# SBUF placement of the matmul operand buffers and the small RMS statistics, with a smaller DMA scratch

A Trainium2 kernel in raw Bass, reviewed for correctness before it was run.

## The reference

~~~python
import numpy as np
import jax
import jax.numpy as jnp
def _softmax(x, axis=-1):
    return jax.nn.softmax(x, axis=axis)
def _gelu(x):
    return jax.nn.gelu(x, approximate=True)
def _silu(x):
    return jax.nn.silu(x)
def _sigmoid(x):
    return jax.nn.sigmoid(x)
def _layernorm(x, axis=-1, eps=1e-05):
    m = jnp.mean(x, axis=axis, keepdims=True)
    v = jnp.var(x, axis=axis, keepdims=True)
    return (x - m) / jnp.sqrt(v + eps)
def _scatter_add(tgt, idx, src, axis=0):
    return tgt.at[idx].add(src)
def _segment_sum(src, seg, n):
    return jax.ops.segment_sum(src, seg, n)
kernel_name = 'mk_decoder_preln_d1_seqx_r8_41138e'
def setup_inputs(seed: int=0):
    np.random.seed(seed)
    _w = jnp.asarray
    def _rec_inputs():
        import jax
        import jax.numpy as jnp
        _rk = jax.random.key(seed)
        x = -0.0003929 + 0.9999 * jax.random.normal(jax.random.fold_in(_rk, 1), (32, 64, 512), jnp.float32)
        _lenS = 64 - jax.random.randint(jax.random.fold_in(_rk, 7), (32,), 0, max(1, 64 // 4) + 1, jnp.int32)
        _lenS2 = 64 - jax.random.randint(jax.random.fold_in(_rk, 8), (32,), 0, max(1, 64 // 4) + 1, jnp.int32)
        _ctx_1024P = jax.random.normal(jax.random.fold_in(_rk, 11), (32, 16, 128), jnp.float32)
        _ctx_1024c = jax.random.dirichlet(jax.random.fold_in(_rk, 511), 0.3 * jnp.ones((16,), jnp.float32), (32, 64))
        _ctx_1024t = jnp.einsum('bsk,bkd->bsd', _ctx_1024c, _ctx_1024P)
        _ctx_1024t = _ctx_1024t * jax.lax.rsqrt(jnp.mean(jnp.square(_ctx_1024t)) + 1e-12) * 0.953939
        ctx_1024 = -1.39393e-06 + 0.999914 * (_ctx_1024t + 0.3 * jax.random.normal(jax.random.fold_in(_rk, 611), (32, 64, 128), jnp.float32))
        _validS = jnp.arange(64)[None, :] < _lenS[:, None]
        _validS2 = jnp.arange(64)[None, :] < _lenS2[:, None]
        _causal = jnp.tril(jnp.ones((64, 64), dtype=bool))
        mask_SxS2_ff0 = jnp.where(jnp.ones((64, 64), dtype=bool), 0.0, -1000000000.0).astype(jnp.float32)
        return (x, ctx_1024, mask_SxS2_ff0)
    x, ctx_1024, mask_SxS2_ff0 = _rec_inputs()
    def _L0_attn_setup():
        import jax, jax.numpy as jnp
        import numpy as np
        B_, L_, HID = (1, 256, 512)
        H, P, N, G, K, CS = (128, 64, 128, 8, 4, 32)
        INTER = H * P
        CONV = INTER + 2 * G * N
        PROJ = INTER + CONV + H
        GS = INTER // G
        EPS = 1e-05
        def _ssd(x, A, Bm, Cm, Dp, dt, dt_bias):
            b, l = x.shape[:2]
            nc = l // CS
            dt = jax.nn.softplus(dt + dt_bias)
            dt = jnp.clip(dt, 0.0, None)
            dA = dt * A
            rep = H // G
            Bh = jnp.repeat(Bm, rep, axis=2)
            Ch = jnp.repeat(Cm, rep, axis=2)
            xc = x.reshape(b, nc, CS, H, P)
            Bc = Bh.reshape(b, nc, CS, H, N)
            Cc = Ch.reshape(b, nc, CS, H, N)
            dtc = dt.reshape(b, nc, CS, H)
            cum = jnp.cumsum(dA.reshape(b, nc, CS, H), axis=2)
            Ldec = jnp.exp(cum[:, :, :, None, :] - cum[:, :, None, :, :])
            mask = jnp.tril(jnp.ones((CS, CS), bool))
            Ldec = jnp.where(mask[None, None, :, :, None], Ldec, 0.0)
            scores = jnp.einsum('bcihn,bcjhn->bcijh', Cc, Bc) * Ldec * dtc[:, :, None, :, :]
            y_intra = jnp.einsum('bcijh,bcjhp->bcihp', scores, xc)
            dlast = jnp.exp(cum[:, :, -1:, :] - cum)
            states = jnp.einsum('bcjh,bcjhn,bcjhp->bchpn', dtc * dlast, Bc, xc)
            cdec = jnp.exp(cum[:, :, -1, :])
            def step(s, inp):
                st, dc = inp
                return (dc[:, :, None, None] * s + st, s)
            s0 = jnp.zeros((b, H, P, N), x.dtype)
            _, prev = jax.lax.scan(step, s0, (jnp.moveaxis(states, 1, 0), jnp.moveaxis(cdec, 1, 0)))
            prev = jnp.moveaxis(prev, 0, 1)
            y_inter = jnp.einsum('bcihn,bchpn->bcihp', Cc * jnp.exp(cum)[..., None], prev)
            y = (y_intra + y_inter).reshape(b, l, H, P) + Dp[None, None, :, None] * x
            return y
        key = jax.random.key(seed)
        ks = jax.random.split(key, 5)
        s = 0.02
        return {'input_states': jax.random.normal(ks[0], (B_, L_, HID), jnp.float32), 'in_proj_w': jax.random.normal(ks[1], (PROJ, HID), jnp.float32) * s, 'conv_w': jax.random.normal(ks[2], (CONV, 1, K), jnp.float32) * 0.2, 'conv_b': jnp.zeros((CONV,), jnp.float32), 'dt_bias': jnp.ones((H,), jnp.float32), 'A_log': jnp.log(jnp.arange(1, H + 1, dtype=jnp.float32)), 'D': jnp.ones((H,), jnp.float32), 'norm_w': jnp.ones((INTER,), jnp.float32), 'out_w': jax.random.normal(ks[3], (HID, INTER), jnp.float32) * s}
    _L0_attn_all = _L0_attn_setup()
    _L0_attn_in = {k: v for k, v in _L0_attn_all.items() if k in ('in_proj_w', 'conv_w', 'conv_b', 'dt_bias', 'A_log', 'D', 'norm_w', 'out_w')}
    del _L0_attn_all
    def _L0_xattn_setup():
        import math
        import jax, jax.numpy as jnp
        import numpy as np
        N_HEADS = 32
        N_KV_HEADS = 8
        N_REP = N_HEADS // N_KV_HEADS
        HEAD_DIM = 512 // N_HEADS
        key = jax.random.key(seed)
        kq, kk, kv = jax.random.split(key, 3)
        B, S, T = (2, 256, 256)
        q = jax.random.normal(kq, (B, S, N_HEADS * HEAD_DIM), dtype=jnp.float32)
        k = jax.random.normal(kk, (B, T, N_KV_HEADS * HEAD_DIM), dtype=jnp.float32)
        v = jax.random.normal(kv, (B, T, N_KV_HEADS * HEAD_DIM), dtype=jnp.float32)
        mask = jnp.zeros((S, T), dtype=jnp.float32)
        return {'q': q, 'k': k, 'v': v, 'start_pos': 0, 'mask': mask}
    _L0_xattn_all = _L0_xattn_setup()
    _L0_xattn_in = {k: v for k, v in _L0_xattn_all.items() if k in ()}
    del _L0_xattn_all
    def _L0_ffn_setup():
        import jax, jax.numpy as jnp
        import numpy as np
        LORA_R = 16
        SCALE = 16.0 / np.sqrt(16.0)
        NUM_EXPERTS = 4
        TOP_K = 2
        IN_F = 512
        OUT_F = 512
        key = jax.random.key(seed)
        k_x, k_a, k_b, k_r = jax.random.split(key, 4)
        x = jax.random.normal(k_x, (2, 256, IN_F), dtype=jnp.float32)
        A = jax.random.normal(k_a, (NUM_EXPERTS, LORA_R, IN_F), dtype=jnp.float32) * (1.0 / np.sqrt(IN_F))
        B = jax.random.normal(k_b, (NUM_EXPERTS, OUT_F, LORA_R), dtype=jnp.float32) * 0.02
        Wr = jax.random.normal(k_r, (NUM_EXPERTS, IN_F), dtype=jnp.float32) * 0.02
        return {'x': x, 'A': A, 'B': B, 'Wr': Wr}
    _L0_ffn_all = _L0_ffn_setup()
    _L0_ffn_in = {k: v for k, v in _L0_ffn_all.items() if k in ('A', 'B', 'Wr')}
    del _L0_ffn_all
    return {'x': x, 'ctx_1024': ctx_1024, 'mask_SxS2_ff0': mask_SxS2_ff0, 'L0_attn_in_proj_w': _L0_attn_in['in_proj_w'], 'L0_attn_conv_w': _L0_attn_in['conv_w'], 'L0_attn_conv_b': _L0_attn_in['conv_b'], 'L0_attn_dt_bias': _L0_attn_in['dt_bias'], 'L0_attn_A_log': _L0_attn_in['A_log'], 'L0_attn_D': _L0_attn_in['D'], 'L0_attn_norm_w': _L0_attn_in['norm_w'], 'L0_attn_out_w': _L0_attn_in['out_w'], 'L0_ffn_A': _L0_ffn_in['A'], 'L0_ffn_B': _L0_ffn_in['B'], 'L0_ffn_Wr': _L0_ffn_in['Wr']}
def reference(x, ctx_1024, mask_SxS2_ff0, L0_attn_in_proj_w, L0_attn_conv_w, L0_attn_conv_b, L0_attn_dt_bias, L0_attn_A_log, L0_attn_D, L0_attn_norm_w, L0_attn_out_w, L0_ffn_A, L0_ffn_B, L0_ffn_Wr):
    import jax
    import jax.numpy as jnp
    def _L0_attn_ref(input_states, in_proj_w, conv_w, conv_b, dt_bias, A_log, D, norm_w, out_w):
        import jax, jax.numpy as jnp
        import numpy as np
        B_, L_, HID = (1, 256, 512)
        H, P, N, G, K, CS = (128, 64, 128, 8, 4, 32)
        INTER = H * P
        CONV = INTER + 2 * G * N
        PROJ = INTER + CONV + H
        GS = INTER // G
        EPS = 1e-05
        def _ssd(x, A, Bm, Cm, Dp, dt, dt_bias):
            b, l = x.shape[:2]
            nc = l // CS
            dt = jax.nn.softplus(dt + dt_bias)
            dt = jnp.clip(dt, 0.0, None)
            dA = dt * A
            rep = H // G
            Bh = jnp.repeat(Bm, rep, axis=2)
            Ch = jnp.repeat(Cm, rep, axis=2)
            xc = x.reshape(b, nc, CS, H, P)
            Bc = Bh.reshape(b, nc, CS, H, N)
            Cc = Ch.reshape(b, nc, CS, H, N)
            dtc = dt.reshape(b, nc, CS, H)
            cum = jnp.cumsum(dA.reshape(b, nc, CS, H), axis=2)
            Ldec = jnp.exp(cum[:, :, :, None, :] - cum[:, :, None, :, :])
            mask = jnp.tril(jnp.ones((CS, CS), bool))
            Ldec = jnp.where(mask[None, None, :, :, None], Ldec, 0.0)
            scores = jnp.einsum('bcihn,bcjhn->bcijh', Cc, Bc) * Ldec * dtc[:, :, None, :, :]
            y_intra = jnp.einsum('bcijh,bcjhp->bcihp', scores, xc)
            dlast = jnp.exp(cum[:, :, -1:, :] - cum)
            states = jnp.einsum('bcjh,bcjhn,bcjhp->bchpn', dtc * dlast, Bc, xc)
            cdec = jnp.exp(cum[:, :, -1, :])
            def step(s, inp):
                st, dc = inp
                return (dc[:, :, None, None] * s + st, s)
            s0 = jnp.zeros((b, H, P, N), x.dtype)
            _, prev = jax.lax.scan(step, s0, (jnp.moveaxis(states, 1, 0), jnp.moveaxis(cdec, 1, 0)))
            prev = jnp.moveaxis(prev, 0, 1)
            y_inter = jnp.einsum('bcihn,bchpn->bcihp', Cc * jnp.exp(cum)[..., None], prev)
            y = (y_intra + y_inter).reshape(b, l, H, P) + Dp[None, None, :, None] * x
            return y
        b, l, _ = input_states.shape
        proj = input_states @ in_proj_w.T
        gate = proj[..., :INTER]
        xBC = proj[..., INTER:INTER + CONV]
        dt = proj[..., INTER + CONV:]
        xin = jnp.moveaxis(xBC, 1, 2)
        conv = jax.lax.conv_general_dilated(xin, conv_w, (1,), [(K - 1, 0)], dimension_numbers=('NCH', 'OIH', 'NCH'), feature_group_count=CONV)
        xBC = jax.nn.silu(jnp.moveaxis(conv, 1, 2) + conv_b)
        hs = xBC[..., :INTER].reshape(b, l, H, P)
        Bm = xBC[..., INTER:INTER + G * N].reshape(b, l, G, N)
        Cm = xBC[..., INTER + G * N:].reshape(b, l, G, N)
        A = -jnp.exp(A_log)
        y = _ssd(hs, A, Bm, Cm, D, dt, dt_bias).reshape(b, l, INTER)
        g = y * jax.nn.silu(gate)
        gg = g.reshape(b, l, G, GS)
        var = jnp.mean(gg * gg, axis=-1, keepdims=True)
        g = (gg * jax.lax.rsqrt(var + EPS)).reshape(b, l, INTER) * norm_w
        return g @ out_w.T
    def _L0_xattn_ref(q, k, v, start_pos, mask):
        import math
        import jax, jax.numpy as jnp
        import numpy as np
        N_HEADS = 32
        N_KV_HEADS = 8
        N_REP = N_HEADS // N_KV_HEADS
        HEAD_DIM = 512 // N_HEADS
        b, s, _ = q.shape
        t = k.shape[1]
        xq = q.reshape(b, s, N_KV_HEADS, N_REP, HEAD_DIM)
        xk = k.reshape(b, t, N_KV_HEADS, HEAD_DIM)
        xv = v.reshape(b, t, N_KV_HEADS, HEAD_DIM)
        scores = jnp.einsum('bsgrd,btgd->bgrst', xq, xk) / math.sqrt(HEAD_DIM)
        scores = scores + mask
        probs = jax.nn.softmax(scores.astype(jnp.float32), axis=-1).astype(q.dtype)
        out = jnp.einsum('bgrst,btgd->bsgrd', probs, xv)
        return out.reshape(b, s, N_HEADS * HEAD_DIM)
    def _L0_ffn_ref(x, A, B, Wr):
        import jax, jax.numpy as jnp
        import numpy as np
        LORA_R = 16
        SCALE = 16.0 / np.sqrt(16.0)
        NUM_EXPERTS = 4
        TOP_K = 2
        IN_F = 512
        OUT_F = 512
        orig_shape = x.shape
        flat = x.reshape(-1, orig_shape[-1])
        logits = flat @ Wr.T
        topk_vals, topk_idx = jax.lax.top_k(logits, TOP_K)
        T = flat.shape[0]
        neg_inf = jnp.finfo(logits.dtype).min
        sparse = jnp.full_like(logits, neg_inf)
        rows = jnp.arange(T)[:, None]
        sparse = sparse.at[rows, topk_idx].set(topk_vals)
        gates = jax.nn.softmax(sparse, axis=-1)
        mid = jnp.einsum('tf,erf->ter', flat, A)
        all_deltas = jnp.einsum('ter,eor->teo', mid, B) * SCALE
        delta = jnp.sum(gates[:, :, None] * all_deltas, axis=1)
        return delta.reshape(*orig_shape[:-1], -1)
    x = x + _L0_attn_ref(_layernorm(x, axis=-1), L0_attn_in_proj_w, L0_attn_conv_w, L0_attn_conv_b, L0_attn_dt_bias, L0_attn_A_log, L0_attn_D, L0_attn_norm_w, L0_attn_out_w)
    x = x + _L0_xattn_ref(_layernorm(x, axis=-1), ctx_1024, ctx_1024, 0, mask_SxS2_ff0)
    x = x + _L0_ffn_ref(_layernorm(x, axis=-1), L0_ffn_A, L0_ffn_B, L0_ffn_Wr)
    return x
_drawn_inputs = setup_inputs
def setup_inputs(seed=0):
    import zlib
    import numpy as np
    out = dict(_drawn_inputs(seed))
    spreads = {'mask_SxS2_ff0': (0.0, 0.8),
     'L0_attn_conv_b': (0.0, 0.1),
     'L0_attn_dt_bias': (1.0, 0.6),
     'L0_attn_D': (1.0, 0.2),
     'L0_attn_norm_w': (1.0, 0.2)}
    factors = {'L0_attn_A_log': 8.0}
    for name, (base, spread) in spreads.items():
        noise = np.random.default_rng([zlib.crc32(name.encode()), seed]).standard_normal(out[name].shape)
        drawn = base * np.exp(spread * noise) if base else spread * noise
        out[name] = jnp.asarray(drawn.astype(out[name].dtype))
    for name, factor in factors.items():
        out[name] = (out[name] * factor).astype(out[name].dtype)
    return out
~~~

## The kernel before

This version passed the check below.

Parts that the change does not touch are left out, as marked.

~~~python
import numpy as np
import concourse.bass as bass
from concourse import mybir
from collections import namedtuple
from contextlib import ExitStack
P = 128
NSEQ, SEQ, HID = 32, 64, 512
TOKENS = NSEQ * SEQ
KT = HID // P
HEADS, HDIM, NSTATE, GROUPS, TAPS = 128, 64, 128, 8, 4
INTER = HEADS * HDIM
HPG = HEADS // GROUPS
CPG = INTER // GROUPS // P
TB = 512
NTB = TOKENS // TB
SPB = TB // SEQ
QT = TB // P
ITERS = NTB * GROUPS
UNITS = 2 + 2 * CPG
CONVS = 2 + CPG
PARAMS = 5 * CONVS + CPG
KV, REP, HD = 8, 4, 16
EXPERTS, RANK = 4, 16
LORA_SCALE = 16.0 / 16.0 ** 0.5
MIDW = EXPERTS * RANK
NTILE = TOKENS // P
ORDER = ["B", "C"] + [f"{kind}{c}" for c in range(CPG) for kind in "XG"]
CONV_ORDER = [u for u in ORDER if u[0] != "G"]
RAW_W, RAW_O = 5, 2
RING_W, RING_O = 6, 4
GATES = 3
SUMS = CPG - 1
def decoder_kernel(nc, x, ctxv, amask, wt, wdt, owt, params, dtb, alog, ffa, ffb,
                   ident, c_mask, c_bd, c_v2, c_eq, out):
    F32, F32R = mybir.dt.float32, mybir.dt.float32r
    ACT, ALU, AX = mybir.ActivationFunctionType, mybir.AluOpType, mybir.AxisListType
    CUM = nc.dram_tensor("cum_scr", [NTB, 2, HEADS, QT, SEQ], F32, kind="Internal").ap()
    WS = nc.dram_tensor("ws_scr", [GROUPS, UNITS, P, 2 * KT * P], F32, kind="Internal").ap()
    OWS = nc.dram_tensor("ows_scr", [GROUPS, CPG, P, 2 * HID], F32, kind="Internal").ap()
    outer = ExitStack()
    with outer:
        def alloc(stack):
            def sb(name, shape, dt=F32, align=None):
                wide = 4 * int(np.prod(shape[1:])) >= 256
                return stack.enter_context(nc.sbuf_tensor(name, shape, dt, align_bytes=align or (64 if wide else 32)))
            return sb
        def sem(name):
            return outer.enter_context(nc.semaphore(name))
        sb = alloc(outer)
        id_sb = sb("id_sb", [P, P])
        half_neg = sb("half_neg", [P, QT])
        ones = sb("ones", [P, 1])
        am = sb("am", [P, SEQ])
        bd = sb("bd", [P, KV // 2])
        v2m = sb("v2m", [P, P])
        eq = sb("eq", [P, EXPERTS * EXPERTS])
        wa = sb("wa", [P, KT, MIDW + EXPERTS])
        cmask = sb("cmask", [P, SEQ])
        cpar = sb("cpar", [P, 5 * CONVS])
        dpar = sb("dpar", [P, CPG])
        dts = sb("dts", [P, QT, HPG])
        msv = sb("msv", [P, QT])
        rms = sb("rms", [P, QT])
        st6 = sb("st6", [P, QT, 6])
        mv = sb("mv", [P, QT, 2])
        ve = sb("ve", [P, QT])
        rstd = sb("rstd", [P, QT])
        spare = sb("spare", [P, 1])
        dtbs = sb("dtbs", [P, 1])
        als = sb("als", [P, 1])
        nega = sb("nega", [P, 3])
        acb = sb("acb", [P, 2, QT, HID], align=2048)
        wb = sb("wb", [MIDW, HID])
        p_in = [outer.enter_context(nc.psum_tensor(f"p_in{b}", [P, 512], F32)) for b in range(2)]
        p_y = outer.enter_context(nc.psum_tensor("p_y", [P, 2, 512], F32))
        p_out = [outer.enter_context(nc.psum_tensor(f"p_out{b}", [P, 512], F32)) for b in range(QT)]
        main = ExitStack()
        sb = alloc(main)
        w_ring = sb("w_ring", [P, RING_W, 2, KT, P], F32R, align=2048)
        loop = ExitStack()
        sb = alloc(loop)
        xnb = [sb(f"xnb{b}", [P, 2, KT, TB], F32R, align=2048) for b in range(2)]
        dtk = sb("dtk", [P, 2, QT, HEADS])
        cumk = sb("cumk", [P, 2, QT, HEADS])
        decay = sb("decay", [P, 2, 8, QT, SEQ])
        b_t = sb("b_t", [P, TB])
        c_t = sb("c_t", [P, TB])
        cv = sb("cv", [P, 2, TB])
        x_t = sb("x_t", [P, 2, TB])
        x_tok = sb("x_tok", [P, 2, QT, P])
        sg = sb("sg", [P, GATES, TB])
        t_y = sb("t_y", [P, 2, TB])
        g_f = sb("g_f", [P, 2, TB])
        o_ring = sb("o_ring", [P, RING_O, 2, HID], F32R, align=2048)
        g_hi = sb("g_hi", [P, 2, TB], F32R, align=2048)
        g_lo = sb("g_lo", [P, 2, TB], F32R, align=2048)
        g_sq = sb("g_sq", [P, 2, TB])
        ss = sb("ss", [P, TB])
        cbt = sb("cbt", [P, QT, SEQ])
        par_all = sb("par_all", [P, GROUPS, PARAMS])
        xt = sb("xt", [P, HID])
        wd = sb("wd", [P, 2, KT, P], F32R)
        dtraw = sb("dtraw", [P, TB])
        d_e = sb("d_e", [P, TB])
        d_s = sb("d_s", [P, TB])
        cum = sb("cum", [P, TB])
        VW = 2 * HD + 2
        TILE_WIDE = (("sc", [2, 2, 2 * KV // 2, SEQ]), ("row", [HID]), ("col", [KT, P]), ("x2s", [HID]))
        TILE_REST = (("p_t", [REP, KV // 2, P]), ("ctx", [P]), ("ctx_t", [P]), ("v2r", [2, P]), ("v2", [2, KV // 2, VW]), ("kbd", [2, KV // 2, SEQ]),
                     ("mid", [MIDW + EXPERTS]), ("midg", [MIDW]), ("m_t", [P]), ("mx", [REP * KV]), ("sm", [REP * KV]), ("rs", [REP * KV]),
                     ("st", [6]), ("mv", [2]), ("ve", [1]), ("rd", [1]), ("nm", [1]), ("nb", [1]), ("pw", [EXPERTS * EXPERTS]), ("pe", [EXPERTS * EXPERTS]),
                     ("rank", [EXPERTS]), ("lmax", [1]), ("gates", [EXPERTS]), ("gsum", [1]))
        Tile = namedtuple("Tile", [name for name, _ in TILE_WIDE + TILE_REST])
        def tile_part(sb, part, tag):
            return {name: sb(f"{name}_{tag}", [MIDW if name == "m_t" else P] + shape) for name, shape in part}
        rest = tile_part(sb, TILE_REST, "l")
        raw = ExitStack()
        sb = alloc(raw)
        raw_w = sb("raw_w", [P, RAW_W, KT * P])
        raw_o = sb("raw_o", [P, RAW_O, HID + 1])
        raw.close()
        wide = ExitStack()
        loop_tile = Tile(**tile_part(alloc(wide), TILE_WIDE, "l"), **rest)
        wide.close()
        loop.close()
        main.close()
        tail = ExitStack()
        sb = alloc(tail)
        tail_tiles = [Tile(**tile_part(sb, TILE_WIDE, q), **tile_part(sb, TILE_REST, q)) for q in range(QT)]
        tail.close()
        const_in = sem("const_in"); const_cp = sem("const_cp"); par_in = sem("par_in")
        x0_in = [sem(f"x0_in{q}") for q in range(QT)]; xt_in = sem("xt_in")
        var_done = sem("var_done"); rstd_done = sem("rstd_done"); xn_done = sem("xn_done")
        xtr_done = sem("xtr_done"); xh_done = sem("xh_done"); xl_done = sem("xl_done")
        dtp_done = sem("dtp_done"); dtr_done = sem("dtr_done")
        wd_in = sem("wd_in"); wdh_done = sem("wdh_done"); wdl_done = sem("wdl_done")
        e_done = sem("e_done"); dtf_done = sem("dtf_done"); dtt_done = sem("dtt_done"); dtk_done = sem("dtk_done")
        cumt_done = sem("cumt_done"); cum_done = sem("cum_done"); cum_st = sem("cum_st")
        raww_in = [sem(f"raww_in{s}") for s in range(RAW_W)]; whi_done = sem("whi_done"); wlo_done = sem("wlo_done")
        rawo_in = [sem(f"rawo_in{s}") for s in range(RAW_O)]; ohi_done = sem("ohi_done"); olo_done = sem("olo_done")
        w_st = [sem(f"w_st{s}") for s in range(RING_W)]; w_ld = [sem(f"w_ld{s}") for s in range(RING_W)]
        o_st = [sem(f"o_st{s}") for s in range(RING_O)]; o_ld = [sem(f"o_ld{s}") for s in range(RING_O)]
        e_in = [sem("e_in0"), sem("e_in1")]; acc_in = [sem("acc_in0"), sem("acc_in1")]
        acc_done = sem("acc_done")
        par_done = sem("par_done"); dpar_done = sem("dpar_done")
        in_done = sem("in_done"); tap0_done = sem("tap0_done"); conv_done = sem("conv_done")
        silu_done = sem("silu_done"); gate_done = sem("gate_done")
        dif_done = sem("dif_done"); clamp_done = sem("clamp_done"); exp_done = sem("exp_done"); cb_done = sem("cb_done"); cbt_done = sem("cbt_done")
        s_done = sem("s_done"); tr_done = sem("tr_done"); xtok_done = sem("xtok_done")
        y_done = sem("y_done"); yread = sem("yread"); g_done = sem("g_done")
        sq_done = sem("sq_done"); ghi_done = sem("ghi_done"); glo_done = sem("glo_done"); ss_done = sem("ss_done")
        out_done = sem("out_done"); ms_done = sem("ms_done"); msv_done = sem("msv_done"); rms_done = sem("rms_done")
        dve_own = sem("dve_own"); act_own = sem("act_own"); tap_own = sem("tap_own"); ln_own = sem("ln_own")
        dif_first = sem("dif_first"); clamp_first = sem("clamp_first"); exp_first = sem("exp_first"); s_first = sem("s_first")
        first_in = [sem(f"first_in{h}") for h in range(2)]
        nega_done = sem("nega_done"); cst_done = sem("cst_done"); hold = sem("hold"); dts_done = sem("dts_done")
        post_const = sem("post_const"); tile_in = sem("tile_in"); tail_in = [sem(f"tail_in{q}") for q in range(QT)]
        var1_done = sem("var1_done"); rstd1_done = sem("rstd1_done"); rd_done = [sem("rd_done0"), sem("rd_done1")]; var2_done = sem("var2_done"); rstd2_done = sem("rstd2_done"); x2_done = sem("x2_done")
        qn_done = sem("qn_done"); qt_done = sem("qt_done"); qtc_done = sem("qtc_done"); ct_done = sem("ct_done"); ctc_done = sem("ctc_done")
        v2_done = sem("v2_done"); v1_done = sem("v1_done"); kbd_done = sem("kbd_done"); part_done = sem("part_done"); sum_done = sem("sum_done")
        qk_done = [sem(f"qk_done{h}") for h in range(2)]; sc_done = [sem(f"sc_done{h}") for h in range(2)]; sc_copied = [sem(f"sc_copied{h}") for h in range(2)]
# ... lines 162 to 188 left out
        FIRST_SPLITS = 5
        LOOP_TILES = QT * (NTB - 1)
        TAIL_PE = {2: (2, 4, 8, 13), 3: (3, 7, 10, 16), 5: (6, 12, 14, 21), 7: (11, 17, 19, 24), 8: (15, 20, 22, 27), 9: (18, 23, 25, 29), 12: (26, 30, 31, 35), 13: (28, 32, 33, 37), 15: (34, 36, 39, 42), 16: (38, 40, 41, 43), 17: (0,), 18: (5,), 19: (9,), 20: (1,)}
        TAIL_ACT = {2: (3, 7, 12, 16), 4: (13, 17, 19, 25), 6: (15, 21, 23, 29), 7: (14, 20, 22, 28), 8: (18, 24, 26, 31), 12: (30, 36, 37, 44), 13: (32, 38, 39, 46), 14: (33, 40, 43, 47), 15: (42, 45, 48, 49), 17: (0,), 18: (2,), 19: (9,), 20: (8,), 21: (1, 4, 6, 11), 22: (27, 34, 35, 41), 23: (5,), 24: (10,)}
        TAIL_DVE = {0: (0, 1, 3, 5), 3: (None, 7, 11, 17), 4: (6, 9, 12, 18), 5: (None, 13, 15, 20), 6: (8, 14, 16, 22), 10: (19, 23, 25, 29), 11: (21, 24, 26, 30), 14: (27, 31, 32, 35), 15: (28, 33, 34, 36), 16: (37, 38, 39, 40), 17: (2,), 18: (4,), 19: (10,)}
        TAIL_POOL = {0: (2, 3, 5, 7), 1: (1, 4, 6, 9), 4: (8, 11, 12, 15), 6: (10, 13, 14, 17), 11: (16, 18, 19, 20), 17: (0,)}
        TAIL_BANKS = ((p_in[0][:, :], p_in[1][:, :]), (p_out[0][:, :], p_out[1][:, :]),
# ... lines 196 to 214 left out
        def _(sp):
# ... lines 216 to 258 left out
            sp.dma_start(par_all[:, :, :], params).then_inc(par_in, 16)
            sp.dma_start(acb[:, 1, :, :], x[TB:2 * TB, :].rearrange("(h p) d -> p h d", p=P)).then_inc(acc_in[1], 16)
            for k in range(RING_W):
                split_unit(0, k)
# ... lines 263 to 285 left out
            def body(tb, g):
# ... lines 287 to 298 left out
                def refill_outs(step):
                    for w in outs_of(step):
                        go, c = (g, w) if w < CPG else (g + 1, w - CPG)
                        gone = go >= GROUPS if isinstance(go, int) else False
                        if tb == 0 and not gone:
                            split_out(go, c)
# ... lines 305 to 309 left out
                for step in range(-1, CPG):
# ... lines 311 to 315 left out
                    if step == 1 and first_g and tb >= 2:
                        sp.wait_ge(x2_done, QT * (tb - 1))
                        sp.dma_start(acb[:, tb % 2, :, :], x[tb * TB:(tb + 1) * TB, :].rearrange("(h p) d -> p h d", p=P)) \
                            .then_inc(acc_in[tb % 2], 16)
                    if step == 5 and tb + 1 < NTB and g < QT - 1:
# ... lines 321 to 348 left out
                    for v in later_units:
                        gv, k = ahead(g, v)
                        gone = gv >= GROUPS if isinstance(gv, int) else False
                        if tb == 0 and not gone:
                            split_unit(gv, k)
# ... lines 354 to 381 left out
        def _(pe):
            def mm(o, l, r, first, last):
                return nc.tensor.matmul(o, lhsT=l, rhs=r, start=first, stop=last)
            def normal_tile(tile, src, bank):
                pe.wait_ge(xn_done, tile + 1)
                for k in range(KT):
                    ins = nc.tensor.transpose(bank[:, k * P:(k + 1) * P], src[:, k * P:(k + 1) * P], id_sb[:, :])
                ins.then_inc(xtr_done, 1)
            def step_sizes(b):
                j = 0
                for w, a in ((0, 0), (1, 0), (0, 1)):
                    if a == 1:
                        pe.wait_ge(xl_done, QT * (b + 1))
                    elif w == 0:
                        pe.wait_ge(xh_done, QT * (b + 1))
                    for kt in range(KT):
                        ins = mm(p_y[:, 1, :], wd[:, w, kt, :], xnb[b % 2][:, a, kt, :], j == 0, j == 3 * KT - 1)
                        j += 1
                ins.then_inc(dtp_done, 1)
# ... lines 401 to 412 left out
            def unit(k, tb, g, n, between=None):
# ... lines 414 to 435 left out
                for w, a in ((0, 0), (0, 1), (1, 0)):
                    if a == 1 and between is not None:
                        to_tokens(between, n)
                    for kt in range(KT):
                        ins = mm(in_bank(k, n), w_ring[:, k % RING_W, w, kt, :], xnb[tb % 2][:, a, kt, :], j == 0, j == 3 * KT - 1)
                        j += 1
                ins.then_inc(in_done, 1)
# ... lines 443 to 486 left out
            def slot(k, tb, g, n):
                t, u = opening(tb, g), closing(tb, g)
                y0, y1 = p_y[:, 0, :], p_y[:, 1, :]
                S = loop_tile
# ... lines 491 to 538 left out
            def scores_and_mask(t, S, half, banks):
# ... lines 540 to 544 left out
                for rl in range(2):
                    cols = slice(rl * 2 * P, (rl + 1) * 2 * P)
                    for j in range(2):
                        part = slice(j * SEQ, (j + 1) * SEQ)
                        for s in range(2):
                            rows = slice(s * SEQ, (s + 1) * SEQ)
                            mm(banks[j][rows, cols], S.col[part, 2 * half + rl, rows],
                               S.kbd[part, s, :, :].rearrange("p e t -> p (e t)"), True, False)
                    for j in range(2):
                        part = slice(j * SEQ, (j + 1) * SEQ)
                        for s in range(2):
                            rows = slice(s * SEQ, (s + 1) * SEQ)
                            ins = mm(banks[j][rows, cols].rearrange("p (e t) -> p e t", t=SEQ), id_sb[part, part],
                                     am[part, :].unsqueeze(1).broadcast_to([SEQ, KV // 2, SEQ]), False, True)
                ins.then_inc(qk_done[half], 1)
            def scores(t, S, half, banks):
# ... lines 561 to 605 left out
            def experts_in(t, S, y0):
                pe.wait_ge(fn_done, t + 1)
                for k in range(KT):
                    ins = nc.tensor.transpose(y0[:, k * P:(k + 1) * P], S.row[:, k * P:(k + 1) * P], id_sb[:, :])
                ins.then_inc(ft_done, 1)
            def low_rank(t, S, y0):
                pe.wait_ge(ftc_done, t + 1)
                for k in range(KT):
                    ins = mm(y0[:, 0:MIDW + EXPERTS], S.col[:, k, :], wa[:, k, :], k == 0, k == KT - 1)
                ins.then_inc(midp_done, 1)
            def gated(t, S, y0):
# ... lines 617 to 643 left out
            def project(c, tb, n, tiles=range(QT)):
# ... lines 645 to 652 left out
                for h in tiles:
                    tok = slice(h * P, (h + 1) * P)
                    for j, (ga, wo) in enumerate(((g_hi, 0), (g_hi, 1), (g_lo, 0))):
                        ins = mm(p_out[h][:, :], ga[:, c % 2, tok], o_ring[:, c % RING_O, wo, :], c == 0 and j == 0, c == CPG - 1 and j == 2)
                if tiles[-1] == QT - 1:
# ... lines 658 to 725 left out
            for h in range(QT):
                tok = slice(h * P, (h + 1) * P)
                mm(p_y[:, 1, h:h + 1], ss[:, tok], ones[:, :], True, False)
                mm(p_y[:, 1, h:h + 1], g_sq[:, 0, tok], ones[:, :], False, False)
                ins = mm(p_y[:, 1, h:h + 1], g_sq[:, 1, tok], ones[:, :], False, True)
            ins.then_inc(ms_done, 1)
            project(CPG - 2, NTB - 1, ITERS - 1, range(2, QT))
# ... lines 733 to 735 left out
            for h in range(QT):
                tok = slice(h * P, (h + 1) * P)
                for j, (ga, wo) in enumerate(((g_hi, 0), (g_hi, 1), (g_lo, 0))):
                    ins = mm(p_out[h][:, :], ga[:, c % 2, tok], o_ring[:, c % RING_O, wo, :], False, j == 2)
                ins.then_inc(part_done, 1)
                if h == 0:
# ... lines 742 to 744 left out
            KEPT_BUSY = {(2, 0): 4, (3, 0): 3, (12, 3): 6}
# ... lines 746 to 789 left out
        def _(act):
            def copy(dst, src, func=ACT.Copy, **kw):
                return nc.scalar.activation(dst, src, func, **kw)
            def high(tile, dst, bank):
                act.wait_ge(xtr_done, tile + 1)
                copy(dst, bank.rearrange("p (k t) -> p k t", k=KT)).then_inc(xh_done, 1)
            def raw_steps(b):
                act.wait_ge(dtp_done, b + 1)
# ... lines 798 to 811 left out
            for q in range(QT):
                high(q, xnb[0][:, 0, :, q * P:(q + 1) * P], p_out[q][:, :])
            def split_w(g, k, busy=None):
                turn, slot = divmod(UNITS * g + k, RAW_W)
# ... lines 816 to 856 left out
            def silu_table():
                copy(spare[:, :], half_neg[:, 0:1], ACT.Silu)
            def gate(c, n):
                act.wait_ge(in_done, UNITS * n + 3 + 2 * c + 1)
# ... lines 861 to 872 left out
            def g_high(c, n):
                act.wait_ge(g_done, CPG * n + c + 1)
                if c >= 2 or not first(n):
                    act.wait_ge(out_done, CPG * n + c - 1)
                copy(g_hi[:, c % 2, :], g_f[:, c % 2, :]).then_inc(ghi_done, 1)
            def square(c, n):
                act.wait_ge(g_done, CPG * n + c + 1)
# ... lines 880 to 981 left out
            def slot(k, tb, g):
                t, u = opening(tb, g), closing(tb, g)
                y0, y1 = p_y[:, 0, :], p_y[:, 1, :]
                S = loop_tile
# ... lines 986 to 991 left out
                if k == 3 and coming(tb, g) is not None:
                    tile = coming(tb, g)
                    high(tile, xnb[(tb + 1) % 2][:, 0, :, (tile % QT) * P:(tile % QT + 1) * P], y1)
                if k == 4 and t is not None:
                    if t >= 1:
# ... lines 997 to 1093 left out
        def _(dve):
            V = nc.vector
            own = [0]
            def link(ins):
                own[0] += 1
                ins.then_inc(dve_own, 1)
                dve.wait_ge(dve_own, own[0])
            V.memset(half_neg[:, :], -0.5).then_inc(cst_done, 1)
            V.memset(ones[:, :], 1.0).then_inc(cst_done, 1)
            link(V.memset(nega[:, 2:3], 0.0))
# ... lines 1104 to 1123 left out
            def low(tile, dst, hi, bank):
                dve.wait_ge(xh_done, tile + 1)
                V.tensor_tensor(dst, bank.rearrange("p (k t) -> p k t", k=KT), hi.bitcast(F32), ALU.subtract).then_inc(xl_done, 1)
            def lows(q):
                tok = slice(q * P, (q + 1) * P)
                low(q, xnb[0][:, 1, :, tok], xnb[0][:, 0, :, tok], p_out[q][:, :])
            for q in range(QT):
                dve.wait_ge(x0_in[q], 16)
# ... lines 1132 to 1149 left out
            def softplus(b, parts):
                half = (slice(0, TB // 2), slice(TB // 2, TB))
                for part in parts:
                    if part == 0:
# ... lines 1154 to 1245 left out
            def variance(n):
                dve.wait_ge(ms_done, n + 1)
                V.tensor_scalar(msv[:, :], p_y[:, 1, 0:QT], 1.0 / (CPG * P), 1e-5, ALU.mult, ALU.add).then_inc(msv_done, 1)
            def accumulate(tb, n):
                if tb >= 1:
                    dve.wait_ge(acc_in[tb % 2], 16 * ((tb + 1) // 2))
                dve.wait_ge(out_done, CPG * (n + 1))
                dve.wait_ge(rms_done, n + 1)
                for h in range(QT):
                    ins = V.scalar_tensor_tensor(acb[:, tb % 2, h, :], p_out[h][:, :], rms[:, h:h + 1], acb[:, tb % 2, h, :], ALU.mult, ALU.add)
                ins.then_inc(acc_done, 1)
            dve.wait_ge(par_in, 16)
            parameters(0)
            softplus(0, (*range(16), 17, 18))
            def early(k, tb, g):
                t, u, tile = opening(tb, g), closing(tb, g), coming(tb, g)
                S = loop_tile
# ... lines 1263 to 1276 left out
            def late(k, tb, g):
                t, u, tile = opening(tb, g), closing(tb, g), coming(tb, g)
                y0, y1 = p_y[:, 0, :], p_y[:, 1, :]
                S = loop_tile
# ... lines 1281 to 1287 left out
                if k == 3 and tile is not None:
                    tok = slice((tile % QT) * P, (tile % QT + 1) * P)
                    low(tile, xnb[(tb + 1) % 2][:, 1, :, tok], xnb[(tb + 1) % 2][:, 0, :, tok], y1)
                if k == 3 and former(u) is not None:
                    result(u - 1, S, y0)
# ... lines 1293 to 1502 left out
            def accumulate_tile(q):
                if q == 0:
                    dve.wait_ge(out_done, CPG * ITERS - 1)
                    dve.wait_ge(rms_done, ITERS)
                dve.wait_ge(part_done, q + 1)
                x1 = acb[:, (NTB - 1) % 2, q, :]
                V.scalar_tensor_tensor(x1, p_out[q][:, :], rms[:, q:q + 1], x1, ALU.mult, ALU.add).then_inc(sum_done, 1)
            def stage(k, q, t, S, y0, y1):
                x1 = acb[:, (NTB - 1) % 2, q, :]
                if k == 0:
                    accumulate_tile(q)
                    dve.wait_ge(sum_done, q + 1)
                    moments_and_mean(S, x1).then_inc(var1_done, 1)
                if k in (3, 5):
                    scored(t, S, k // 4, (y0, y1))
                if k in (4, 6):
                    maxima(t, S, k // 2 - 2)
                if k == 10:
                    attended_totals(t, S, (y0, y1))
                    dve.wait_ge(at_read, t + 1)
                    V.tensor_tensor(S.x2s[:, :], S.row[:, :], x1, ALU.add).then_inc(x2_done, 1)
                if k == 11:
                    dve.wait_ge(x2_done, t + 1)
                    moments_and_mean(S, S.x2s[:, :]).then_inc(var2_done, 1)
                if k == 14:
                    logits(t, S)
                if k == 15:
                    experts(t, S)
                if k == 16:
                    result(t, S, y0)
                if k == 17:
                    logits(LOOP_TILES - 1, loop_tile)
                if k == 18:
                    experts(LOOP_TILES - 1, loop_tile)
                if k == 19:
                    result(LOOP_TILES - 1, loop_tile, p_y[:, 0, :])
            waves(stage, TAIL_DVE)
        @block.gpsimd
        def _(pool):
            T = nc.gpsimd.tensor_tensor
            pool.wait_ge(cst_done, 2)
            def deviation(tile):
                pool.wait_ge(var_done, tile + 1)
                T(rstd[:, 0:1], ve[:, 0:1], half_neg[:, 0:1], ALU.pow).then_inc(rstd_done, 1)
            pool.wait_ge(var_done, QT)
            T(rstd[:, :], ve[:, :], half_neg[:, :], ALU.pow).then_inc(rstd_done, QT)
            def w_low(g, k):
                pool.wait_ge(whi_done, UNITS * g + k + 1)
                T(w_ring[:, k % RING_W, 1, :, :].rearrange("p k c -> p (k c)"), raw_w[:, (UNITS * g + k) % RAW_W, :],
                  w_ring[:, k % RING_W, 0, :, :].rearrange("p k c -> p (k c)").bitcast(F32), ALU.subtract).then_inc(wlo_done, 1)
            for k in range(RING_W):
                w_low(0, k)
            def g_low(c, n):
                pool.wait_ge(ghi_done, CPG * n + c + 1)
                T(g_lo[:, c % 2, :], g_f[:, c % 2, :], g_hi[:, c % 2, :].bitcast(F32), ALU.subtract).then_inc(glo_done, 1)
            def sum_squares(c, n):
                if c == 1:
                    if not first(n):
                        pool.wait_ge(ms_done, n)
                    a = g_sq[:, 0, :]
                else:
                    pool.wait_ge(ss_done, SUMS * n + c - 1)
                    a = ss[:, :]
                pool.wait_ge(sq_done, CPG * n + c + 1)
                T(ss[:, :], a, g_sq[:, c % 2, :], ALU.add).then_inc(ss_done, 1)
            def inverse_rms(n):
                pool.wait_ge(msv_done, n + 1)
                T(rms[:, :], msv[:, :], half_neg[:, :], ALU.pow).then_inc(rms_done, 1)
            def deviation_of(t, S, var, done):
                pool.wait_ge(var, t + 1)
                T(S.rd[:, :], S.ve[:, :], half_neg[:, 0:1], ALU.pow).then_inc(done, 1)
            def keys_values(t, S):
                pool.wait_ge(ctc_done, t + 1)
                if t == 0:
                    pool.wait_ge(post_const, 16 * 7)
                T(S.kbd[:, :, :, :], S.ctx_t[:, :].rearrange("p (s t) -> p s t", s=2).unsqueeze(2).broadcast_to([P, 2, KV // 2, SEQ]),
                  bd[:, :].unsqueeze(1).unsqueeze(3).broadcast_to([P, 2, KV // 2, SEQ]), ALU.mult).then_inc(kbd_done, 1)
                T(S.v2[:, :, :, 0:2 * HD], S.v2r[:, :, :].rearrange("p s (g c) -> p s g c", g=KV // 2),
                  v2m[:, :].rearrange("p (g c) -> p g c", g=KV // 2).unsqueeze(1).broadcast_to([P, 2, KV // 2, 2 * HD]), ALU.mult).then_inc(v2_done, 1)
            def shifted(t, S, half):
                pool.wait_ge(mx_done[half], t + 1)
                v, part = S.sc[:, half, :, :, :].rearrange("p j g t -> p (j g) t"), REP * KV // 2
                T(v, v, S.mx[:, half * part:(half + 1) * part].unsqueeze(2).broadcast_to([P, part, SEQ]), ALU.subtract).then_inc(sub_done[half], 1)
            def differences_half(half):
                pool.wait_ge(first_in[half], 32)
                if half == 0:
                    pool.wait_ge(dtk_done, 2)
                else:
                    pool.wait_ge(clamp_first, 1)
                dv = decay[:, 0, quad(half), :, :]
                last = cumk[:, 0, :, quad(half)].rearrange("p q h -> p h q")
                T(dv, dv, last.unsqueeze(3).broadcast_to([P, 4, QT, SEQ]), ALU.subtract).then_inc(dif_first if half == 0 else dif_done, 1)
            def differences(tb, g, blk, n):
                pool.wait_ge(e_in[blk], 32 * (n + blk))
                if isinstance(g, int) and g == 0:
                    pool.wait_ge(dtk_done, 2 * (tb + 1))
                last = cumk[:, tb % 2, :, bass.ds(g * HPG + blk * 8, 8)].rearrange("p q h -> p h q")
                T(decay[:, blk, :, :, :], decay[:, blk, :, :, :], last.unsqueeze(3).broadcast_to([P, 8, QT, SEQ]), ALU.subtract) \
                    .then_inc(dif_done, 1)
            def body(tb, g):
                n = number(tb, g)
                begun = not first(n)
                def refill(step):
                    if tb == 0:
                        for v in units_of(step):
                            gv, k = ahead(g, v)
                            if not (isinstance(gv, int) and gv >= GROUPS):
                                w_low(gv, k)
                if begun:
                    g_low(CPG - 2, n - 1)
                    sum_squares(CPG - 2, n - 1)
                    sum_squares(CPG - 1, n - 1)
                    g_low(CPG - 1, n - 1)
                refill(-1)
                t, u = opening(tb, g), closing(tb, g)
                S = loop_tile
                if u is not None:
                    for half in range(2):
                        shifted(u, S, half)
                for k in range(1, CPG):
                    if k == 1 and begun:
                        differences(tb, g, 1, n)
                    if k == 1 and not begun:
                        for half in range(2):
                            differences_half(half)
                    if k == 1 and begun and coming(tb, g) is not None:
                        deviation(coming(tb, g))
                    if k == 1 and tb == 0 and begun:
                        pool.wait_ge(clamp_done, 2 * n + 2)
                    if begun or k != 2:
                        refill(k - 1)
                    else:
                        pool.wait_ge(g_done, 2)
# ... lines 1636 to 1666 left out
            def deviation_and_shift(q, t, S, part, var, done):
                pool.wait_ge(var, t + 1)
                T(S.rd[:, :], S.ve[:, :], half_neg[:, 0:1], ALU.pow).then_inc(rd_done[part], 1)
                pool.wait_ge(rd_done[part], q + 1)
                T(S.nb[:, :], S.nm[:, :], S.rd[:, :], ALU.mult).then_inc(done, 1)
            def stage(k, q, t, S, y0, y1):
                if k == 17:
                    inverse_rms(ITERS - 1)
                if k == 0:
                    deviation_and_shift(q, t, S, 0, var1_done, rstd1_done)
                if k == 1:
                    pool.wait_ge(tail_in[q], 48)
                    keys_values(t, S)
                if k in (4, 6):
                    shifted(t, S, k // 2 - 2)
                if k == 11:
                    deviation_and_shift(q, t, S, 1, var2_done, rstd2_done)
            waves(stage, TAIL_POOL)
def c2(a):
    return np.ascontiguousarray(a)
def kernel(**inputs):
    import concourse.bacc as bacc
    from concourse.bass_utils import run_bass_kernel_spmd
    a = {k: np.asarray(v) for k, v in inputs.items()}
    w = a["L0_attn_in_proj_w"]
    gate_w, x_w = w[:INTER], w[INTER:2 * INTER]
    b_w = w[2 * INTER:2 * INTER + GROUPS * NSTATE]
    c_w = w[2 * INTER + GROUPS * NSTATE:2 * INTER + 2 * GROUPS * NSTATE]
    dt_w = w[2 * INTER + 2 * GROUPS * NSTATE:]
    def unit_rows(m, g, name):
        gate, xx, b, c = m
        if name == "B":
            return b[g * P:(g + 1) * P]
        if name == "C":
            return c[g * P:(g + 1) * P]
        src = xx if name[0] == "X" else gate
        o = (g * CPG + int(name[1:])) * P
        return src[o:o + P]
    def k_major(rows):
        return rows.T.reshape(KT, P, P).transpose(1, 0, 2).reshape(P, KT * P)
    wt = c2(np.stack([np.stack([k_major(unit_rows((gate_w, x_w, b_w, c_w), g, u)) for u in ORDER]) for g in range(GROUPS)]))
    wdt = c2(k_major(dt_w))
    cw = np.concatenate([a["L0_attn_conv_w"][:, 0, :], a["L0_attn_conv_b"][:, None]], axis=1)
    cx, cb_, cc = cw[:INTER], cw[INTER:INTER + GROUPS * NSTATE], cw[INTER + GROUPS * NSTATE:]
    dch = np.broadcast_to(a["L0_attn_D"][:, None], (HEADS, HDIM)).reshape(GROUPS, CPG, P)
    params = c2(np.stack([np.concatenate([unit_rows((None, cx, cb_, cc), g, u) for u in CONV_ORDER] + [dch[g].T], axis=1)
                          for g in range(GROUPS)], axis=1))
    owt = a["L0_attn_out_w"].T.reshape(GROUPS, CPG, P, HID)
    nw = a["L0_attn_norm_w"].reshape(GROUPS, CPG, P, 1)
    owt = c2(np.concatenate([owt, nw], axis=3))
    ffa = np.concatenate([a["L0_ffn_A"].reshape(MIDW, HID), a["L0_ffn_Wr"]]).T
    ffa = c2(ffa.reshape(KT, P, MIDW + EXPERTS).transpose(1, 0, 2))
    ffb = c2(a["L0_ffn_B"].transpose(0, 2, 1).reshape(MIDW, HID))
    f = np.float32
    r = np.arange(P)
    c_mask = (r[:, None] % SEQ <= np.arange(SEQ)).astype(f)
    c_bd = (((r[:, None] // HD) % 4 == np.arange(KV // 2)) * HD ** -0.5).astype(f)
    c_v2 = (r[:, None] // SEQ == (r // HD) % 2).astype(f)
    e = np.arange(EXPERTS)
    c_eq = c2(np.broadcast_to((e[None, :] < e[:, None]).astype(f).reshape(1, -1), (P, EXPERTS * EXPERTS)))
    ctx = a["ctx_1024"].reshape(TOKENS, P)
    arrays = {
        "x": c2(a["x"].reshape(TOKENS, HID)), "ctxv": c2(ctx), "amask": c2(a["mask_SxS2_ff0"]),
        "wt": wt, "wdt": wdt, "owt": owt, "params": params,
        "dtb": c2(a["L0_attn_dt_bias"][:, None]), "alog": c2(a["L0_attn_A_log"][:, None]),
        "ffa": ffa, "ffb": ffb, "ident": np.eye(P, dtype=f),
        "c_mask": c_mask, "c_bd": c_bd, "c_v2": c_v2, "c_eq": c_eq,
    }
    nc = bacc.Bacc("TRN2", target_bir_lowering=False, num_devices=1)
    aps = {n: nc.dram_tensor(n, v.shape, mybir.dt.from_np(v.dtype), kind="ExternalInput").ap() for n, v in arrays.items()}
    aps["out"] = nc.dram_tensor("out", (TOKENS, HID), mybir.dt.float32, kind="ExternalOutput").ap()
    decoder_kernel(nc, **aps)
    res = run_bass_kernel_spmd(nc, [arrays], core_ids=[0])
    return res.results[0]["out"].reshape(NSEQ, SEQ, HID)
~~~

## The change

The change moves the float32r operand buffers `xnb0`, `xnb1`, `g_hi` and `g_lo` off their 2048-byte boundaries so that they start at small chosen offsets. The small tensors `rms` and `msv`, plus a filler called `gap`, provide those offsets, so little space is spent on pure padding. `rms` is widened to 32 bytes for this and its live part is addressed as `rms[:, 0:QT]`. The DMA descriptor scratch is cut to 8192 bytes to pay for the extra alignment before `o_ring`.

~~~diff
--- before.py
+++ after.py
@@ -58,10 +58,8 @@
         cmask = sb("cmask", [P, SEQ])
         cpar = sb("cpar", [P, 5 * CONVS])
         dpar = sb("dpar", [P, CPG])
         dts = sb("dts", [P, QT, HPG])
-        msv = sb("msv", [P, QT])
-        rms = sb("rms", [P, QT])
         st6 = sb("st6", [P, QT, 6])
         mv = sb("mv", [P, QT, 2])
         ve = sb("ve", [P, QT])
         rstd = sb("rstd", [P, QT])
@@ -78,9 +76,12 @@
         sb = alloc(main)
         w_ring = sb("w_ring", [P, RING_W, 2, KT, P], F32R, align=2048)
         loop = ExitStack()
         sb = alloc(loop)
-        xnb = [sb(f"xnb{b}", [P, 2, KT, TB], F32R, align=2048) for b in range(2)]
+        rms = sb("rms", [P, 2 * QT], align=32)
+        xnb = [sb("xnb0", [P, 2, KT, TB], F32R, align=32)]
+        gap = sb("gap", [P, 124], align=16)
+        xnb.append(sb("xnb1", [P, 2, KT, TB], F32R, align=16))
         dtk = sb("dtk", [P, 2, QT, HEADS])
         cumk = sb("cumk", [P, 2, QT, HEADS])
         decay = sb("decay", [P, 2, 8, QT, SEQ])
         b_t = sb("b_t", [P, TB])
@@ -91,10 +92,11 @@
         sg = sb("sg", [P, GATES, TB])
         t_y = sb("t_y", [P, 2, TB])
         g_f = sb("g_f", [P, 2, TB])
         o_ring = sb("o_ring", [P, RING_O, 2, HID], F32R, align=2048)
-        g_hi = sb("g_hi", [P, 2, TB], F32R, align=2048)
-        g_lo = sb("g_lo", [P, 2, TB], F32R, align=2048)
+        msv = sb("msv", [P, QT], align=16)
+        g_hi = sb("g_hi", [P, 2, TB], F32R, align=16)
+        g_lo = sb("g_lo", [P, 2, TB], F32R, align=16)
         g_sq = sb("g_sq", [P, 2, TB])
         ss = sb("ss", [P, TB])
         cbt = sb("cbt", [P, QT, SEQ])
         par_all = sb("par_all", [P, GROUPS, PARAMS])
@@ -1566,9 +1568,9 @@
                 pool.wait_ge(sq_done, CPG * n + c + 1)
                 T(ss[:, :], a, g_sq[:, c % 2, :], ALU.add).then_inc(ss_done, 1)
             def inverse_rms(n):
                 pool.wait_ge(msv_done, n + 1)
-                T(rms[:, :], msv[:, :], half_neg[:, :], ALU.pow).then_inc(rms_done, 1)
+                T(rms[:, 0:QT], msv[:, :], half_neg[:, :], ALU.pow).then_inc(rms_done, 1)
             def deviation_of(t, S, var, done):
                 pool.wait_ge(var, t + 1)
                 T(S.rd[:, :], S.ve[:, :], half_neg[:, 0:1], ALU.pow).then_inc(done, 1)
             def keys_values(t, S):
@@ -1731,9 +1733,9 @@
         "dtb": c2(a["L0_attn_dt_bias"][:, None]), "alog": c2(a["L0_attn_A_log"][:, None]),
         "ffa": ffa, "ffb": ffb, "ident": np.eye(P, dtype=f),
         "c_mask": c_mask, "c_bd": c_bd, "c_v2": c_v2, "c_eq": c_eq,
     }
-    nc = bacc.Bacc("TRN2", target_bir_lowering=False, num_devices=1)
+    nc = bacc.Bacc("TRN2", target_bir_lowering=False, num_devices=1, dynamic_dma_scratch_size=8192)
     aps = {n: nc.dram_tensor(n, v.shape, mybir.dt.from_np(v.dtype), kind="ExternalInput").ap() for n, v in arrays.items()}
     aps["out"] = nc.dram_tensor("out", (TOKENS, HID), mybir.dt.float32, kind="ExternalOutput").ap()
     decoder_kernel(nc, **aps)
     res = run_bass_kernel_spmd(nc, [arrays], core_ids=[0])
~~~

## The check

The check is the build for the chip, then a run in the instruction-level simulator with its race detector on. The run must end, and the outputs must be finite and agree with the reference within bounds. The ways it can end:

A. it passes
B. a data race: two accesses to the same memory (SBUF, PSUM or DRAM) that nothing orders, a PSUM bank conflict among them
C. a semaphore race: a wait that different increments can meet, or an increment or clear that is not ordered with a wait and can change what the wait sees
D. deadlock or hang: instructions wait on each other for ever, whether the build finds the cycle, the simulator stops, or the run times out
E. NaN or inf turns up in an output or on the way
F. wrong values: finite, but they differ from the reference by more than the check allows
G. a read of memory that was never written or still holds another tile's data, or an access out of bounds
H. the build refuses the kernel: no space, an operand or instruction that the hardware rules do not allow, or a check of the builder such as low-precision accumulation
I. the chip stops the program with an error

## The review, before the run

**Lifetime of `rms` (highest risk).** `rms` used to be allocated on `outer`, which nothing overlays. It is now the first tensor of `loop`. `loop` and `main` are closed before `tail` is allocated, so the tail tiles reuse those addresses from the start of `w_ring`.

Call that start W. `acb` is 2048-aligned and 16384 bytes long, and `wb` is 2048 bytes, so W is itself 2048-aligned with no padding. `w_ring` is 6·2·4·128·4 = 24576 bytes, so `rms` occupies W+24576 to W+24608.

Tail tile 0, in bytes from W:
- `sc` 0–8192, `row` to 10240, `col` to 12288, `x2s` to 14336.
- `p_t` to 22528, `ctx` to 23040, `ctx_t` to 23552, `v2r` to 24576.
- `v2` 24576–25664.

So `v2` of tail tile 0 starts exactly on `rms`. Before the change these bytes were the start of `xnb0`. That buffer is idle in the last block, since tb = 3 uses `xnb1`.

**Is `rms` still live then?** Yes.
- The tail calls `inverse_rms(ITERS - 1)` at Pool position 0 (`17: (0,)`).
- DVE reads `rms[:, q:q + 1]` in `accumulate_tile(q)` at positions 0, 1, 3 and 5 (`0: (0, 1, 3, 5)`).
- Pool position 1 is `keys_values` of tile 0 (`1: (1, 4, 6, 9)`). It writes `S.v2[:, :, :, 0:2 * HD]` on all partitions, and its first four floats are the four `rms` columns.

**What orders the DVE reads before that write?** `keys_values` waits for `tail_in[0]` (a DMA) and `ctc_done` (the context copy). Its `post_const` wait applies only at t == 0. None of these counts DVE's `sum_done`. The context copy is in the ACT code, though that body is not shown. It would run well before DVE position 5.

`accumulate_tile` waits for `rms_done` and `part_done`. These order it after the `rms` write but do not hold Pool back. The Pool write of `v2` and the DVE reads of `rms` are therefore unordered. If Pool wins, tiles 1 to 3 are scaled by masked context values, so the numbers would be wrong too. The race detector should speak before the output comparison.

**`msv`.** It lands at W+131072, after `o_ring`. Four tail tiles of 29632 bytes end at W+118528, so it is clear. `msv_done` and `rms_done` still order its use inside the loop.

**Other overlays that shift.**
- `xnb1` now starts at W+41488, `dtk` at W+57920, `decay` ends at W+82496 and `o_ring` starts at W+114688.
- The `ctx`/`v2r` loads of tile 1 still land in `xnb1`, those of tile 2 in the end of `decay` and `b_t`, and those of tile 3 in the second half of `g_f`.
- They meet the same buffers as before, apart from tile 3 leaving `o_ring` for padding. The existing fences should cover them, although those lines are not shown.

**Space.** The old layout ends near 212744 bytes against about 212992 usable. The new one adds about 2112 bytes: 2048 from realigning `o_ring` and 64 from `msv` and the padding after `g_lo`. That would not fit with the 16 KiB scratch, but it fits with 8 KiB. The visible DMAs are all issued from `sp`, so the smaller scratch looks harmless.

**Alignment and shapes.** A 16-byte start is a multiple of 4, so fp32 element alignment holds. An `align` of 16 being refused by the allocator is a small risk. `rms[:, 0:QT]` matches `msv` and `half_neg` at [P, 4]. `gap` is never read.

**Semaphores, PSUM, numerics.** No count, wait, bank or arithmetic changes, so no new deadlock or semaphore race is visible. No never-written bytes are read.

The place that deserves the least trust is `rms` under `v2` of tail tile 0.

A 4%, B 84%, C 1%, D 1%, E 1%, F 5%, G 1%, H 3%, I 0%

Forecast: B

## The result

The version failed with a data race.

~~~text
RaceCondition: Single-core race (core 0)
WRITE(v2_0) without proper synchronization with prior op READ(rms) which is DVE instruction #3009, but this WRITE is only synchronized with DVE instructions through #3008.
Prior Instruction I-35229 : DVE TensorScalarPtr wait:S[part_done]>=1 out=[dt.float32@acb_set+2048:[[4096, 128], [1, 512]]] in=[dt.float32@p_out0_set:[[512, 128], [1, 512]], dt.float32@rms_set:[[8, 128], [1, 1]], dt.float32@acb_set+2048:[[4096, 128], [1, 512]]] op0=AluOpType.mult reverse0=False op1=AluOpType.add reverse1=False apply_transpose=False is_tensor_scalar_addr=False is_scalar_tensor_tensor=True is_tensor_tensor_scan=False negate_second_output=False  update:S[sum_done]++1
Current Instruction I-37350 :  PL TensorTensor out=[dt.float32@v2_0_set:[[272, 128], [34, 8], [1, 32]]] in=[dt.float32@v2r_0_set:[[256, 128], [1, 256]], dt.float32@v2m_set:[[128, 128], [0, 2], [1, 128]]] op=AluOpType.mult  update:S[v2_done]++1
~~~

## The repair

A later version passed the same check. Against the failing version:

~~~diff
--- before.py
+++ after.py
@@ -55,35 +55,35 @@
         v2m = sb("v2m", [P, P])
         eq = sb("eq", [P, EXPERTS * EXPERTS])
         wa = sb("wa", [P, KT, MIDW + EXPERTS])
         cmask = sb("cmask", [P, SEQ])
         cpar = sb("cpar", [P, 5 * CONVS])
         dpar = sb("dpar", [P, CPG])
         dts = sb("dts", [P, QT, HPG])
         st6 = sb("st6", [P, QT, 6])
         mv = sb("mv", [P, QT, 2])
-        ve = sb("ve", [P, QT])
+        rms = sb("rms", [P, QT])
         rstd = sb("rstd", [P, QT])
         spare = sb("spare", [P, 1])
         dtbs = sb("dtbs", [P, 1])
         als = sb("als", [P, 1])
         nega = sb("nega", [P, 3])
         acb = sb("acb", [P, 2, QT, HID], align=2048)
         wb = sb("wb", [MIDW, HID])
         p_in = [outer.enter_context(nc.psum_tensor(f"p_in{b}", [P, 512], F32)) for b in range(2)]
         p_y = outer.enter_context(nc.psum_tensor("p_y", [P, 2, 512], F32))
         p_out = [outer.enter_context(nc.psum_tensor(f"p_out{b}", [P, 512], F32)) for b in range(QT)]
         main = ExitStack()
         sb = alloc(main)
         w_ring = sb("w_ring", [P, RING_W, 2, KT, P], F32R, align=2048)
         loop = ExitStack()
         sb = alloc(loop)
-        rms = sb("rms", [P, 2 * QT], align=32)
+        ve = sb("ve", [P, QT])
         xnb = [sb("xnb0", [P, 2, KT, TB], F32R, align=32)]
         gap = sb("gap", [P, 124], align=16)
         xnb.append(sb("xnb1", [P, 2, KT, TB], F32R, align=16))
         dtk = sb("dtk", [P, 2, QT, HEADS])
         cumk = sb("cumk", [P, 2, QT, HEADS])
         decay = sb("decay", [P, 2, 8, QT, SEQ])
         b_t = sb("b_t", [P, TB])
         c_t = sb("c_t", [P, TB])
         cv = sb("cv", [P, 2, TB])
@@ -1563,19 +1563,19 @@
                         pool.wait_ge(ms_done, n)
                     a = g_sq[:, 0, :]
                 else:
                     pool.wait_ge(ss_done, SUMS * n + c - 1)
                     a = ss[:, :]
                 pool.wait_ge(sq_done, CPG * n + c + 1)
                 T(ss[:, :], a, g_sq[:, c % 2, :], ALU.add).then_inc(ss_done, 1)
             def inverse_rms(n):
                 pool.wait_ge(msv_done, n + 1)
-                T(rms[:, 0:QT], msv[:, :], half_neg[:, :], ALU.pow).then_inc(rms_done, 1)
+                T(rms[:, :], msv[:, :], half_neg[:, :], ALU.pow).then_inc(rms_done, 1)
             def deviation_of(t, S, var, done):
                 pool.wait_ge(var, t + 1)
                 T(S.rd[:, :], S.ve[:, :], half_neg[:, 0:1], ALU.pow).then_inc(done, 1)
             def keys_values(t, S):
                 pool.wait_ge(ctc_done, t + 1)
                 if t == 0:
                     pool.wait_ge(post_const, 16 * 7)
                 T(S.kbd[:, :, :, :], S.ctx_t[:, :].rearrange("p (s t) -> p s t", s=2).unsqueeze(2).broadcast_to([P, 2, KV // 2, SEQ]),
                   bd[:, :].unsqueeze(1).unsqueeze(3).broadcast_to([P, 2, KV // 2, SEQ]), ALU.mult).then_inc(kbd_done, 1)
~~~

## Which parts matter

Each of these was run through the same check:

- only the part of the repair at lines 1572 to 1572 (from `T(rms[:, 0:QT], msv[:, :], half_neg[:, :], ALU.pow).then_inc(rms_done,`) of the failing version: was refused by the build ("AssertionError: tensor_tensor free size mismatch: AP[0] has 8 elements per partition, AP[1] has 4 elements per partition /   line 1666, in _: iterations(pool, body) /   line 180, in iterations: body(tb, g)")
- the repair without its part at lines 1572 to 1572 (from `T(rms[:, 0:QT], msv[:, :], half_neg[:, :], ALU.pow).then_inc(rms_done,`) of the failing version: passed the check

## Why

**The fault.** The change moves `rms` from the `outer` stack, which nothing overlays, to the front of the `loop` stack:

`rms = sb("rms", [P, 2 * QT], align=32)`

`loop` and `main` are closed before `tail` is opened, so the tail tiles take the same addresses from the start of `w_ring`. Call that start W. `w_ring` is 6·2·4·128·4 = 24576 bytes per partition, so `rms` begins at W+24576.

In tail tile 0 the tensors before `v2` are `sc` 8192, `row` 2048, `col` 2048, `x2s` 2048, `p_t` 8192, `ctx` 512, `ctx_t` 512 and `v2r` 1024 bytes. They add up to 24576, so `v2_0` also begins at W+24576. Elements 0 to 3 of `rms` are elements 0 to 3 of `v2_0`.

**The two accesses.** The prior instruction waits for `S[part_done]>=1`, reads `rms_set` and writes `acb_set+2048`. That is buffer 1, tile 0 of `acb`: the operation in `accumulate_tile(0)`, which takes `rms[:, q:q + 1]` as its scalar. The current instruction is the Pool write of `v2_0` in `keys_values`, which increments `v2_done`.

**Why nothing orders them.** In `TAIL_POOL` the entry `17: (0,)` puts `inverse_rms` at position 0. Tile 0's `keys_values` is at position 1 (`1: (1, 4, 6, 9)`), and tile 0's `deviation_and_shift` is at position 2 (`0: (2, 3, 5, 7)`).

The last of these waits on `var1_done`, which DVE raises after `accumulate_tile(0)`. It comes one Pool entry too late to protect the write. Before the write Pool waits for `msv_done`, `tail_in[0]` and `ctc_done`, and none of them follows DVE's read of `rms`.

The tool's message agrees. The write is synchronized with DVE through #3008, and the read is #3009. Which instruction #3008 is, the printed lines do not show; the `variance` operation behind `msv_done` would fit.

`rms_done` orders the write of `rms` before its DVE reads. Before the write of `v2_0` nothing tells Pool that the tail's reads are over, and while `rms` lived in `outer` that write did not need it.

**The repair.** `rms = sb("rms", [P, QT])` goes back to `outer`, in the place where `ve` stood. No tail tile can lie on it there, so the shared bytes are gone. This is a cure and does not just quiet the checker.

`ve` takes the vacated place in `loop`. It is 16 bytes, and the next tensor asks for `align=32`, so `xnb0` stays at W+24608 and the chosen operand offsets are kept. In the printed code `ve` is read only by Pool, for the first block and in `deviation(tile)` inside the loop body. The repaired version passed.

The change from `rms[:, 0:QT]` to `rms[:, :]` has no part in it. The repair without that line passed, since the two slices are equal once `rms` has four columns. That line alone was refused by the build, because `rms` then still has 8 elements per partition against 4.

The rest of the change stayed in the repaired version: `gap`, the 16-byte alignments, `msv` in `loop` and `dynamic_dma_scratch_size=8192`. None of it causes this fault. `msv` sits at W+131072, and the four tail tiles end at W+118528.

**Not settled.** Moving `rms` without putting `ve` in its place was not run. A wait in `keys_values` on `sum_done` was not run either. The tool names the read of tile 0; the reads of tiles 1 to 3 are exposed by the same arithmetic, but no message names them.

## On a chip

Yes, it could do harm. The architecture overview of the Trainium skill says that engines run independently and that unsynchronized access to the same memory is a real hazard; by the code, if Pool wins, columns 0 to 3 of `rms` become context values on partitions 0 to 63 and zeros on partitions 64 to 127, so the last group's part of the `_L0_attn_ref` output, for the last block of tokens, is scaled wrongly or lost. Whether Pool wins on a chip depends on timing that nothing here shows.

## The review in hindsight

The forecast was right, and so was the place. The step that decided it was the lifetime question: `rms` left the stack that is never overlaid, its address was worked out as W+24576, and the running sum of the tail tile showed that "`v2` of tail tile 0 starts exactly on `rms`". It then went through the waits in `keys_values` and found none that counts DVE's reads. The tool names the same two tensors, engines and operations.

One step is weaker than the rest. The review says of the context copy that it "would run well before DVE position 5" and says that, if Pool wins, "tiles 1 to 3 are scaled by masked context values". Positions in `TAIL_ACT`, `TAIL_POOL` and `TAIL_DVE` are program order within each engine, and they do not compare times between engines.

The tool flagged the read of tile 0, which the harm sentence leaves out. The list of Pool positions shows that this read is exposed too: the first wait that follows it, on `var1_done`, is at Pool position 2, after the write at position 1.

## What to carry to other kernels

When a small tensor moves from a long-lived stack to one that is closed and laid over, list its last readers and compute which later tensor takes its bytes. Then look for a wait in the new writer that counts those last reads; a semaphore that orders the old producer before its reader does not make the new writer wait for that reader, even when the new writer is on the producer's own engine, as Pool is here. If a tensor is moved only to set an offset, choose one whose last use is ordered before the space is reused, as the repair did with `ve`.
